# A change to a kernel

A Trainium2 kernel in Tile for eight cores. Each change is traced through the code before it is run; then its result is given, and at the end why.

## The reference

~~~python
import numpy as np
import jax
import jax.numpy as jnp
def _softmax(x, axis=-1):
    return jax.nn.softmax(x, axis=axis)
def _gelu(x):
    return jax.nn.gelu(x, approximate=True)
def _silu(x):
    return jax.nn.silu(x)
def _sigmoid(x):
    return jax.nn.sigmoid(x)
def _layernorm(x, axis=-1, eps=1e-05):
    m = jnp.mean(x, axis=axis, keepdims=True)
    v = jnp.var(x, axis=axis, keepdims=True)
    return (x - m) / jnp.sqrt(v + eps)
def _scatter_add(tgt, idx, src, axis=0):
    return tgt.at[idx].add(src)
def _segment_sum(src, seg, n):
    return jax.ops.segment_sum(src, seg, n)
kernel_name = 'mk_flamingo_gated_d1_seqx_r4_3b7e6b'
def setup_float32(seed: int=0):
    np.random.seed(seed)
    _w = jnp.asarray
    def _rec_inputs():
        import jax
        import jax.numpy as jnp
        _rk = jax.random.key(0)
        x = 7.22e-05 + 1 * jax.random.normal(jax.random.fold_in(_rk, 1), (32, 112, 256), jnp.float32)
        _lenS = 112 - jax.random.randint(jax.random.fold_in(_rk, 7), (32,), 0, max(1, 112 // 4) + 1, jnp.int32)
        _lenS2 = 375 - jax.random.randint(jax.random.fold_in(_rk, 8), (32,), 0, max(1, 375 // 4) + 1, jnp.int32)
        _ctx_1024P = jax.random.normal(jax.random.fold_in(_rk, 11), (32, 16, 256), jnp.float32)
        _ctx_1024c = jax.random.dirichlet(jax.random.fold_in(_rk, 511), 0.3 * jnp.ones((16,), jnp.float32), (32, 375))
        _ctx_1024t = jnp.einsum('bsk,bkd->bsd', _ctx_1024c, _ctx_1024P)
        _ctx_1024t = _ctx_1024t * jax.lax.rsqrt(jnp.mean(jnp.square(_ctx_1024t)) + 1e-12) * 0.953939
        ctx_1024 = 4.13588e-05 + 0.999923 * (_ctx_1024t + 0.3 * jax.random.normal(jax.random.fold_in(_rk, 611), (32, 375, 256), jnp.float32))
        _g = jax.random.normal(jax.random.fold_in(_rk, 9001), (2, 1), jnp.float32)
        _g = jnp.sign(_g) * jnp.maximum(jnp.abs(_g), 1.0) + (_g == 0) * 1.0
        g_xattn = _g[0]
        g_ffn = _g[1]
        return (x, ctx_1024, g_xattn, g_ffn)
    x, ctx_1024, g_xattn, g_ffn = _rec_inputs()
    def _L0_xattn_setup():
        import jax, jax.numpy as jnp
        import numpy as np
        EMB = 256
        HEADS = 16
        HEAD_DIM = EMB // HEADS
        key = jax.random.key(0)
        ks = jax.random.split(key, 11)
        B, S = (4, 512)
        scale = 1.0 / np.sqrt(EMB)
        inp = {'query': jax.random.normal(ks[0], (B, S, EMB), jnp.float32), 'key': jax.random.normal(ks[1], (B, S, EMB), jnp.float32), 'value': jax.random.normal(ks[2], (B, S, EMB), jnp.float32), 'Wq': jax.random.normal(ks[3], (EMB, EMB), jnp.float32) * scale, 'bq': jnp.zeros((EMB,), jnp.float32), 'Wk': jax.random.normal(ks[4], (EMB, EMB), jnp.float32) * scale, 'bk': jnp.zeros((EMB,), jnp.float32), 'Wv': jax.random.normal(ks[5], (EMB, EMB), jnp.float32) * scale, 'bv': jnp.zeros((EMB,), jnp.float32), 'Wo': jax.random.normal(ks[6], (EMB, EMB), jnp.float32) * scale, 'bo': jnp.zeros((EMB,), jnp.float32)}
        return inp
    _L0_xattn_all = _L0_xattn_setup()
    _L0_xattn_in = {k: v for k, v in _L0_xattn_all.items() if k in ('Wq', 'bq', 'Wk', 'bk', 'Wv', 'bv', 'Wo', 'bo')}
    del _L0_xattn_all
    def _L0_ffn_setup():
        import jax, jax.numpy as jnp
        import numpy as np
        B, S, D = (4, 512, 256)
        E, K = (8, 2)
        H = 352
        key = jax.random.key(0)
        kx, kr, k1, k2, k3 = jax.random.split(key, 5)
        s = 0.02
        return {'x': jax.random.normal(kx, (B, S, D), dtype=jnp.float32), 'w_router': jax.random.normal(kr, (E, D), dtype=jnp.float32) * s, 'w1': jax.random.normal(k1, (E, D, H), dtype=jnp.float32) * s, 'w2': jax.random.normal(k2, (E, H, D), dtype=jnp.float32) * s, 'w3': jax.random.normal(k3, (E, D, H), dtype=jnp.float32) * s}
    _L0_ffn_all = _L0_ffn_setup()
    _L0_ffn_in = {k: v for k, v in _L0_ffn_all.items() if k in ('w_router', 'w1', 'w2', 'w3')}
    del _L0_ffn_all
    return {'x': x, 'ctx_1024': ctx_1024, 'g_xattn': g_xattn, 'g_ffn': g_ffn, 'L0_xattn_Wq': _L0_xattn_in['Wq'], 'L0_xattn_bq': _L0_xattn_in['bq'], 'L0_xattn_Wk': _L0_xattn_in['Wk'], 'L0_xattn_bk': _L0_xattn_in['bk'], 'L0_xattn_Wv': _L0_xattn_in['Wv'], 'L0_xattn_bv': _L0_xattn_in['bv'], 'L0_xattn_Wo': _L0_xattn_in['Wo'], 'L0_xattn_bo': _L0_xattn_in['bo'], 'L0_ffn_w_router': _L0_ffn_in['w_router'], 'L0_ffn_w1': _L0_ffn_in['w1'], 'L0_ffn_w2': _L0_ffn_in['w2'], 'L0_ffn_w3': _L0_ffn_in['w3']}
def reference_float32(x, ctx_1024, g_xattn, g_ffn, L0_xattn_Wq, L0_xattn_bq, L0_xattn_Wk, L0_xattn_bk, L0_xattn_Wv, L0_xattn_bv, L0_xattn_Wo, L0_xattn_bo, L0_ffn_w_router, L0_ffn_w1, L0_ffn_w2, L0_ffn_w3):
    import jax
    import jax.numpy as jnp
    def _L0_xattn_ref(query, key, value, Wq, bq, Wk, bk, Wv, bv, Wo, bo):
        import jax, jax.numpy as jnp
        import numpy as np
        EMB = 256
        HEADS = 16
        HEAD_DIM = EMB // HEADS
        B, S, E = query.shape
        H, D = (HEADS, HEAD_DIM)
        def split_heads(x):
            return x.reshape(B, -1, H, D).transpose(0, 2, 1, 3)
        Q = split_heads(query @ Wq + bq)
        K = split_heads(key @ Wk + bk)
        V = split_heads(value @ Wv + bv)
        scores = jnp.einsum('bhqd,bhkd->bhqk', Q, K) / jnp.sqrt(jnp.float32(D))
        attn = jax.nn.softmax(scores, axis=-1)
        out = jnp.einsum('bhqk,bhkd->bhqd', attn, V)
        out = out.transpose(0, 2, 1, 3).reshape(B, S, E)
        return out @ Wo + bo
    def _L0_ffn_ref(x, w_router, w1, w2, w3):
        import jax, jax.numpy as jnp
        import numpy as np
        B, S, D = (4, 512, 256)
        E, K = (8, 2)
        H = 352
        bsz, seqlen, dim = x.shape
        xf = x.reshape(-1, dim)
        scores = jax.nn.softmax(xf @ w_router.T, axis=-1)
        expert_weights, expert_indices = jax.lax.top_k(scores, K)
        h = jax.nn.silu(jnp.einsum('td,edh->eth', xf, w1)) * jnp.einsum('td,edh->eth', xf, w3)
        y = jnp.einsum('eth,ehd->etd', h, w2)
        y_t = jnp.swapaxes(y, 0, 1)
        sel = jnp.take_along_axis(y_t, expert_indices[:, :, None], axis=1)
        out = jnp.sum(expert_weights[:, :, None] * sel, axis=1)
        return out.reshape(bsz, seqlen, dim)
    x = x + jnp.tanh(g_xattn[0]) * _L0_xattn_ref(_layernorm(x, axis=-1), ctx_1024, ctx_1024, L0_xattn_Wq, L0_xattn_bq, L0_xattn_Wk, L0_xattn_bk, L0_xattn_Wv, L0_xattn_bv, L0_xattn_Wo, L0_xattn_bo)
    x = x + jnp.tanh(g_ffn[0]) * _L0_ffn_ref(_layernorm(x, axis=-1), L0_ffn_w_router, L0_ffn_w1, L0_ffn_w2, L0_ffn_w3)
    return x
_drawn_inputs = setup_float32
def setup_float32(seed=0):
    import zlib
    import numpy as np
    out = dict(_drawn_inputs(seed))
    spreads = {'L0_xattn_bq': (0.0, 0.488),
     'L0_xattn_bk': (0.0, 0.8),
     'L0_xattn_bv': (0.0, 0.1),
     'L0_xattn_bo': (0.0, 0.1)}
    factors = {'L0_ffn_w_router': 8.0, 'L0_ffn_w1': 8.0, 'L0_ffn_w2': 8.0, 'L0_ffn_w3': 8.0}
    for name, (base, spread) in spreads.items():
        noise = np.random.default_rng([zlib.crc32(name.encode()), seed]).standard_normal(out[name].shape)
        drawn = base * np.exp(spread * noise) if base else spread * noise
        out[name] = jnp.asarray(drawn.astype(out[name].dtype))
    for name, factor in factors.items():
        out[name] = (out[name] * factor).astype(out[name].dtype)
    return out
def setup_inputs():
    return {k: jnp.asarray(v).astype(jnp.bfloat16) for k, v in setup_float32(0).items()}
def reference(**inputs):
    out = reference_float32(**{k: v.astype(jnp.float32) for k, v in inputs.items()})
    return jax.tree.map(lambda v: v.astype(jnp.bfloat16), out)
~~~

## The kernel

This version passes the check below.

~~~python
from concourse import bass, mybir
F32 = mybir.dt.float32
BF = mybir.dt.bfloat16
F16 = mybir.dt.float16
I32 = mybir.dt.int32
AF = mybir.ActivationFunctionType
OP = mybir.AluOpType
ET = mybir.EngineType
NB, T, D, KT, KP = 4, 112, 256, 3, 125
E, H = 8, 352
def input_shard_spec():
    c = ("core_a", "core_b", "hbm")
    return {"x": (c, None, None), "ctx_1024": (c, None, None)}
def kernel(tc, ins, outs):
    nc = tc.nc
    x, ctx, out = ins["x"], ins["ctx_1024"], outs[0]
    p = "L0_xattn_"
    with (
        tc.sbuf_pool(name="const", bufs=1) as cst,
        tc.sbuf_pool(name="big", bufs=1) as big,
        tc.sbuf_pool(name="work", bufs=2) as wk,
        tc.sbuf_pool(name="small", bufs=4) as sw,
        tc.psum_pool(name="psS", bufs=2) as psS,
        tc.psum_pool(name="psO", bufs=1) as psO,
        tc.psum_pool(name="psM", bufs=3) as psM,
        tc.manual_schedule(engines={ET.PE, ET.Activation, ET.DVE, ET.Pool, ET.SP}),
    ):
        x_sb = [big.tile([T, D], BF, name=f"x_sb{b}") for b in range(NB)]
        ctx_sb = [big.tile([KP, KT, D], BF, name=f"ctx_sb{b}") for b in range(NB)]
        W = {n: cst.tile([128, 2, D], BF, name=n) for n in ("Wk", "Wq", "Wv", "Wo")}
        rows = cst.tile([1, 4, D], BF, name="rows")
        grow = cst.tile([1, 2], BF, name="grow")
        wr_sb = cst.tile([E, D], BF, name="wr_sb")
        w1 = cst.tile([128, E, 2, H], BF, name="w1")
        w3 = cst.tile([128, E, 2, H], BF, name="w3")
        w2 = cst.tile([128, E, 3, D], BF, name="w2")
        def load_w(q, n):
            q.dma_start(out=W[n][:], in_=ins[p + n].rearrange("(k p) c -> p k c", p=128))
        def load_ctx(q, b):
            q.dma_start(out=ctx_sb[b][:], in_=ctx[b].rearrange("(p k) d -> p k d", k=KT))
        load_ctx(nc.sync, 0)
        nc.scalar.dma_start(out=x_sb[0][:], in_=x[0])
        load_w(nc.sync, "Wk")
        load_w(nc.scalar, "Wq")
        for b in range(1, NB):
            nc.sync.dma_start(out=x_sb[b][:], in_=x[b])
        load_w(nc.sync, "Wv")
        load_ctx(nc.sync, 1)
        load_w(nc.sync, "Wo")
        load_ctx(nc.sync, 2)
        load_ctx(nc.sync, 3)
        for e0 in range(0, E, 2):
            es = slice(e0, e0 + 2)
            nc.sync.dma_start(out=w1[:, es], in_=ins["L0_ffn_w1"][es].rearrange("e (k p) h -> p e k h", p=128))
            nc.sync.dma_start(out=w3[:, es], in_=ins["L0_ffn_w3"][es].rearrange("e (k p) h -> p e k h", p=128))
            if e0 % 4 == 0:
                e4 = slice(e0, e0 + 4)
                for k in range(2):
                    nc.sync.dma_start(out=w2[:, e4, k], in_=ins["L0_ffn_w2"][e4, k * 128:(k + 1) * 128].rearrange("e p c -> p e c"))
                nc.sync.dma_start(out=w2[:96, e4, 2], in_=ins["L0_ffn_w2"][e4, 256:352].rearrange("e p c -> p e c"))
        idb = cst.tile([128, 128], BF, name="idb")
        nc.gpsimd.memset(idb[:], 0.0)
        nc.gpsimd.affine_select(out=idb[:], in_=idb[:], compare_op=OP.not_equal, fill=1.0, base=0,
                                pattern=[[-1, 128]], channel_multiplier=1)
        pi = cst.tile([128, 1], I32, name="pi")
        nc.gpsimd.iota(pi[:], pattern=[[0, 1]], base=0, channel_multiplier=1)
        for i, n in enumerate(("bq", "bk")):
            nc.gpsimd.dma_start(out=rows[:, i], in_=ins[p + n].rearrange("(o c) -> o c", o=1))
        def late_small_loads():
            for i, n in enumerate(("bv", "bo")):
                nc.gpsimd.dma_start(out=rows[:, 2 + i], in_=ins[p + n].rearrange("(o c) -> o c", o=1))
            for i, n in enumerate(("g_xattn", "g_ffn")):
                nc.gpsimd.dma_start(out=grow[:, i:i + 1], in_=ins[n].rearrange("(o c) -> o c", o=1))
            nc.gpsimd.dma_start(out=wr_sb[:], in_=ins["L0_ffn_w_router"][:, :])
        onesb = cst.tile([1, 128], BF, name="onesb")
        nc.vector.memset(onesb[:], 1.0)
        onesf = cst.tile([1, T], F32, name="onesf")
        nc.vector.memset(onesf[:], 1.0)
        mhalf = cst.tile([T, NB], F32, name="mhalf")
        nc.vector.memset(mhalf[:], -0.5)
        warm = cst.tile([1, 2], F32, name="warm")
        nc.scalar.activation(warm[:], onesf[:, :2], AF.Exp)
        ctxT = big.tile([128, 2, NB, KT, 128], BF, name="ctxT")
        nc.vector.memset(ctxT[:, :, :, :, KP:], 0.0)
        idh = cst.tile([128, 128], F16, name="idh")
        nc.vector.tensor_copy(idh[:], idb[:])
        nc.vector.tensor_scalar(pi[:], pi[:], 4, 3, OP.arith_shift_right, OP.bitwise_and)
        msk = cst.tile([128, 4], F32, name="msk")
        for v in range(4):
            nc.vector.tensor_scalar(msk[:, v:v + 1], pi[:], float(v), None, OP.is_equal)
        mskq = cst.tile([128, 4], F32, name="mskq")
        nc.vector.tensor_scalar(mskq[:], msk[:], 0.25, None, OP.mult)
        kT = big.tile([128, 2, NB, KT, 128], BF, name="kT")
        V = big.tile([128, NB, KT, 16, 17], BF, name="V")
        qm = [big.tile([128, 2, 4, T], F16, name=f"qm{b}") for b in range(NB)]
        P = [[big.tile([128, 16 * T + 16], BF, name=f"P{i}{k}") for k in range(KT)] for i in range(2)]
        xb = big.tile([T, NB, D], F32, name="xb")
        x1 = big.tile([T, NB, D], F32, name="x1")
        xfT = big.tile([128, 2, NB, T], F16, name="xfT")
        gate = big.tile([T, NB, E], F32, name="gate")
        wrT = cst.tile([128, 2, E], BF, name="wrT")
        mine = big.tile([T, NB, D], BF, name="mine")
        cols = cst.tile([128, 4], F32, name="cols")
        bqm = cst.tile([128, 2, 4], F32, name="bqm")
        tg = cst.tile([128, 2], F32, name="tg")
        def ln_stats(src, n, tag):
            st = wk.tile([T, n, 6], F32, name="st" + tag)
            mv = wk.tile([T, n, 2], F32, name="mv" + tag)
            for i in range(n):
                nc.vector.bn_stats(st[:, i], src[i])
                nc.vector.bn_aggr(mv[:, i], st[:, i])
            rs = wk.tile([T, n], F32, name="rs" + tag)
            nc.gpsimd.tensor_scalar(rs[:], mv[:, :, 1], 1e-5, None, OP.add)
            nc.gpsimd.tensor_tensor(rs[:], rs[:], mhalf[:, :n], OP.pow)
            return mv, rs
        def ln_apply(dst, src, mv, rs, i):
            nc.vector.tensor_scalar(dst, src, mv[:, i, 0:1], rs[:, i:i + 1], OP.subtract, OP.mult)
        def ctx_tr(b):
            for k in range(2):
                cp = psM.tile([128, KT, 128], BF, name="m")
                for t in range(KT):
                    nc.tensor.transpose(cp[:, t, :KP], ctx_sb[b][:, t, k * 128:(k + 1) * 128], idb[:KP, :KP])
                nc.vector.tensor_copy(ctxT[:, k, b, :, :KP], cp[:, :, :KP])
        def k_proj(b, g, act=False):
            kp = psM.tile([128, KT, 128], F32, name="m")
            for k in range(2):
                nc.tensor.matmul(kp[:], lhsT=W["Wk"][:, k, g * 128:(g + 1) * 128], rhs=ctxT[:, k, b], start=k == 0, stop=k == 1)
            if act:
                nc.scalar.activation(kT[:, g, b], kp[:], AF.Identity, bias=cols[:, 2 + g:3 + g])
            else:
                nc.vector.tensor_scalar(kT[:, g, b], kp[:], cols[:, 2 + g:3 + g], None, OP.add)
        def v_proj(b, t):
            vp = psM.tile([128, 16, 16], F32, name="m")
            for k in range(2):
                nc.tensor.matmul(vp[:], lhsT=ctxT[:, k, b, t], rhs=W["Wv"][:, k], start=k == 0, stop=k == 1)
            nc.scalar.activation(V[:, b, t, :, :16], vp[:], AF.Copy)
        def scores(b, t, g):
            s = psS.tile([128, 2, 512], F32, name="s")
            for r in range(2):
                rr = slice(r * 64, r * 64 + 64)
                nc.tensor.matmul(s[:, r, :4 * T], lhsT=kT[rr, g, b, t], rhs=qm[b][rr, g], start=True, stop=True)
            nc.scalar.activation(
                P[b % 2][t][:, g * 8 * T:(g + 1) * 8 * T].rearrange("p (r c) -> p r c", r=2),
                s[:, :, :4 * T], AF.Exp)
        live = {}
        def av(b, t):
            if t == 0:
                live["o", b] = psO.tile([128, 16, 17], F32, name="o")
            o = live["o", b]
            for h in range(16):
                nc.tensor.matmul(o[:, h], lhsT=P[b % 2][t][:KP, h * T:h * T + 128], rhs=V[:KP, b, t, h],
                                 start=(t == 0 and h == 0), stop=t == KT - 1, skip_group_check=True)
            if t == KT - 1:
                rs = sw.tile([T, 16, 1], F32, name="rs")
                nc.vector.reciprocal(rs[:], o[:T, :, 16:17])
                on = wk.tile([T, 16, 16], F16, name="on")
                nc.vector.tensor_tensor(on[:], o[:T, :, :16], rs[:].broadcast_to([T, 16, 16]), OP.mult)
                live["on", b] = on
        def o_tr(b):
            onf = live["on", b][:].rearrange("p h d -> p (h d)")
            op = psM.tile([128, 2, T], F16, name="m")
            for k in range(2):
                nc.tensor.transpose(op[:, k], onf[:, k * 128:(k + 1) * 128], idh[:T, :T])
            oT = wk.tile([128, 2, T], F16, name="oT")
            nc.vector.tensor_copy(oT[:], op[:])
            live["oT", b] = oT
        def o_proj(b):
            oT = live["oT", b]
            ap = psM.tile([T, D], F32, name="m")
            for k in range(2):
                nc.tensor.matmul(ap[:], lhsT=oT[:, k], rhs=W["Wo"][:, k], start=k == 0, stop=k == 1)
            nc.vector.scalar_tensor_tensor(x1[:, b], ap[:], tg[:T, 0:1], xb[:, b], OP.mult, OP.add)
            mv, rs = ln_stats([x1[:, b]], 1, "b")
            xf = wk.tile([T, D], F16, name="xf")
            ln_apply(xf[:], x1[:, b], mv, rs, 0)
            live["xf", b] = xf
        def xf_tr(b):
            xf = live["xf", b]
            fp = psM.tile([128, 2, T], F16, name="m")
            for k in range(2):
                nc.tensor.transpose(fp[:, k], xf[:, k * 128:(k + 1) * 128], idh[:T, :T])
            nc.vector.tensor_copy(xfT[:, :, b], fp[:])
        def router(b):
            lp = psM.tile([T, E], F32, name="m")
            for k in range(2):
                nc.tensor.matmul(lp[:], lhsT=xfT[:, k, b], rhs=wrT[:, k], start=k == 0, stop=k == 1)
            l = sw.tile([T, E], F32, name="l")
            nc.vector.tensor_copy(l[:], lp[:])
            m8 = sw.tile([T, 8], F32, name="m8")
            nc.vector.max(m8[:], l[:])
            nm = sw.tile([T, 1], F32, name="nm")
            nc.vector.tensor_single_scalar(nm[:], m8[:, 0:1], -1.0, OP.mult)
            ex = sw.tile([T, E], F32, name="ex")
            sm = sw.tile([T, 1], F32, name="sm")
            nc.scalar.activation(ex[:], l[:], AF.Exp, bias=nm[:], accum_out=sm[:])
            live["r", b] = l, m8, ex, sm
        def gates(b):
            l, m8, ex, sm = live["r", b]
            nc.vector.reciprocal(sm[:], sm[:])
            nc.vector.tensor_tensor(sm[:], sm[:], tg[:T, 1:2], OP.mult)
            nc.vector.scalar_tensor_tensor(ex[:], l[:], m8[:, 1:2], ex[:], OP.is_ge, OP.mult)
            nc.vector.tensor_scalar(gate[:, b], ex[:], sm[:], None, OP.mult)
        cp = psO.tile([128, 4], F32, name="o")
        for i in range(4):
            nc.tensor.matmul(cp[:, i:i + 1], lhsT=rows[:, i // 2, (i % 2) * 128:(i % 2 + 1) * 128], rhs=onesb[:, :1],
                             start=i == 0, stop=True, skip_group_check=True)
        mv0, rs0 = ln_stats([x_sb[0][:]], 1, "a")
        late_small_loads()
        ctx_tr(0)
        xn0 = wk.tile([T, D], F16, name="xn0")
        ln_apply(xn0[:], x_sb[0][:], mv0, rs0, 0)
        xp = psM.tile([128, 2, T], F16, name="m")
        for k in range(2):
            nc.tensor.transpose(xp[:, k], xn0[:, k * 128:(k + 1) * 128], idh[:T, :T])
        xnT0 = wk.tile([128, 2, T], F16, name="xnT0")
        nc.vector.tensor_copy(cols[:], cp[:])
        nc.vector.tensor_copy(xnT0[:], xp[:])
        for g in range(2):
            nc.vector.tensor_scalar(bqm[:, g], mskq[:], cols[:, g:g + 1], None, OP.mult)
        def q0(g):
            qp = psM.tile([128, T], F32, name="m")
            for k in range(2):
                nc.tensor.matmul(qp[:], lhsT=W["Wq"][:, k, g * 128:(g + 1) * 128], rhs=xnT0[:, k], start=k == 0, stop=k == 1)
            for v in range(4):
                if v < 2:
                    nc.scalar.activation(qm[0][:, g, v], qp[:], AF.Identity, scale=mskq[:, v:v + 1], bias=bqm[:, g, v:v + 1])
                else:
                    nc.vector.tensor_scalar(qm[0][:, g, v], qp[:], mskq[:, v:v + 1], bqm[:, g, v:v + 1], OP.mult, OP.add)
        k_proj(0, 0, act=True)
        q0(0)
        k_proj(0, 1, act=True)
        q0(1)
        def early(j):
            if j == 0:
                for i in range(2):
                    for k in range(KT):
                        nc.gpsimd.memset(P[i][k][:, 16 * T:], 0.0)
                nc.gpsimd.memset(V[:, :, :, :, 16:17], 1.0)
                live["ln"] = ln_stats([x_sb[b][:] for b in range(1, NB)], 3, "c")
                xn = big.tile([T, 3, D], F16, name="xn")
                mv, rs = live["ln"]
                for i in range(3):
                    ln_apply(xn[:, i], x_sb[i + 1][:], mv, rs, i)
                live["xn"] = xn
            elif j == 1:
                xnT = big.tile([128, 2, 3, T], F16, name="xnT")
                for k in range(2):
                    xp = psM.tile([128, 3, T], F16, name="m")
                    for i in range(3):
                        nc.tensor.transpose(xp[:, i], live["xn"][:, i, k * 128:(k + 1) * 128], idh[:T, :T])
                    nc.vector.tensor_copy(xnT[:, k], xp[:])
                live["xnT"] = xnT
            elif j in (2, 3):
                g = j - 2
                qp = psM.tile([128, 3, T], F32, name="m")
                for k in range(2):
                    nc.tensor.matmul(qp[:], lhsT=W["Wq"][:, k, g * 128:(g + 1) * 128], rhs=live["xnT"][:, k], start=k == 0, stop=k == 1)
                q = wk.tile([128, 3, T], F16, name="q")
                nc.vector.tensor_scalar(q[:], qp[:], cols[:, g:g + 1], 0.25, OP.add, OP.mult)
                live["q", g] = q
                for v in range(4):
                    nc.gpsimd.tensor_scalar(qm[1][:, g, v], q[:, 0], msk[:, v:v + 1], None, OP.mult)
                if g == 1:
                    for b in range(2, NB):
                        for gg in range(2):
                            for v in range(4):
                                nc.gpsimd.tensor_scalar(qm[b][:, gg, v], live["q", gg][:, b - 1], msk[:, v:v + 1], None, OP.mult)
            elif j == 4:
                wrp = psM.tile([128, 2, E], BF, name="m")
                for k in range(2):
                    nc.tensor.transpose(wrp[:, k], wr_sb[:, k * 128:(k + 1) * 128], idb[:E, :E])
                nc.vector.tensor_copy(wrT[:], wrp[:])
                cp = psM.tile([128, 4], F32, name="m")
                nc.tensor.matmul(cp[:, :2], lhsT=onesb[:], rhs=grow[:], start=True, stop=True)
                nc.scalar.activation(tg[:], cp[:, :2], AF.Tanh)
                bvc = psM.tile([128, 2], F32, name="m")
                for k in range(2):
                    nc.tensor.matmul(bvc[:, k:k + 1], lhsT=rows[:, 2, k * 128:(k + 1) * 128], rhs=onesb[:, :1],
                                     start=k == 0, stop=True, skip_group_check=True)
                bvs = cst.tile([128, 2], BF, name="bvs")
                nc.vector.tensor_copy(bvs[:], bvc[:])
                live["bvs"] = bvs
            elif j == 5:
                bvs = live["bvs"]
                bp = psM.tile([1, D], F32, name="m")
                for k in range(2):
                    nc.tensor.matmul(bp[:], lhsT=bvs[:, k:k + 1], rhs=W["Wo"][:, k], start=k == 0, stop=k == 1)
                brow = cst.tile([1, D], F32, name="brow")
                nc.vector.tensor_tensor(brow[:], bp[:], rows[:, 3], OP.add)
                live["brow"] = brow
            elif j == 6:
                bb = psM.tile([T, D], F32, name="m")
                nc.tensor.matmul(bb[:], lhsT=onesf[:], rhs=live["brow"][:], start=True, stop=True)
                bbs = cst.tile([T, D], F32, name="bbs")
                nc.vector.tensor_scalar(bbs[:], bb[:], tg[:T, 0:1], None, OP.mult)
                for b in range(NB):
                    nc.gpsimd.tensor_tensor(xb[:, b], bbs[:], x_sb[b][:], OP.add)
        for b in range(NB):
            for j in range(6):
                scores(b, j // 2, j % 2)
                if 6 * b + j <= 6:
                    early(6 * b + j)
                if j < 3:
                    v_proj(b, j)
                if j == 0 and b > 1:
                    router(b - 2)
                if j == 1 and b > 1:
                    gates(b - 2)
                if j == 1 and b:
                    av(b - 1, 2)
                if j == 2 and b:
                    o_tr(b - 1)
                if j == 3:
                    av(b, 0)
                    if b + 1 < NB:
                        ctx_tr(b + 1)
                    if b:
                        o_proj(b - 1)
                if j in (4, 5) and b + 1 < NB:
                    k_proj(b + 1, j - 4)
                if j == 5:
                    av(b, 1)
                    if b:
                        xf_tr(b - 1)
        router(NB - 2)
        every = big.tile([T, 8, NB * D], BF, name="every")
        def hidden(e, bs):
            n = len(bs)
            fs = slice(bs[0], bs[0] + n)
            hs = wk.tile([128, 3, n, T], BF, name="hs")
            for m in range(3):
                mw = min(128, H - m * 128)
                s = psS.tile([128, 2, 512], F32, name="s")
                for i, w in enumerate((w1, w3)):
                    for k in range(2):
                        nc.tensor.matmul(s[:mw, i, :n * T], lhsT=w[:, e, k, m * 128:m * 128 + mw], rhs=xfT[:, k, fs], start=k == 0, stop=k == 1)
                sl = wk.tile([128, n * T], BF, name="sl")
                nc.scalar.activation(sl[:mw], s[:mw, 0, :n * T], AF.Silu)
                nc.vector.tensor_tensor(hs[:mw, m].rearrange("p b t -> p (b t)"), s[:mw, 1, :n * T], sl[:mw], OP.mult)
            return hs
        def project(e, bs, hs):
            for i, b in enumerate(bs):
                y = psM.tile([T, D], F32, name="m")
                for m in range(3):
                    mw = min(128, H - m * 128)
                    nc.tensor.matmul(y[:], lhsT=hs[:mw, m, i], rhs=w2[:mw, e, m], start=m == 0, stop=m == 2)
                dst = mine if e == E - 1 else x1
                nc.vector.scalar_tensor_tensor(dst[:, b], y[:], gate[:, b, e:e + 1], x1[:, b], OP.mult, OP.add)
        tail = [lambda: av(3, 2), lambda: (gates(2), o_tr(3)), lambda: o_proj(3), None, lambda: xf_tr(3),
                lambda: router(3), lambda: gates(3)]
        tail[0]()
        tail[1]()
        tail[2]()
        tail[4]()
        tail[5]()
        tail[6]()
        prev = None
        for bs in ([0, 1], [2, 3]):
            for e in range(E):
                hs = hidden(e, bs)
                if prev:
                    project(*prev)
                prev = (e, bs, hs)
        project(*prev)
        with tc.collective(replica_groups=[list(range(8))], shared_outs=[every[:]], sems=1) as cc:
            (recv,) = cc.sems
            inc = cc.remote_dma_broadcast_einops(every[:], mine[:].rearrange("p b d -> p (b d)"), remote_sem=recv, repeat="R p f -> S p R f")
            cc.wait_inc(recv, inc, acquire=[every[:]])
        nc.sync.dma_start(out=out.rearrange("(r b) t d -> t r b d", r=8), in_=every[:].rearrange("p r (b d) -> p r b d", b=NB))
~~~

## The check

Each version is built for the chip and then run in the instruction-level simulator with its race detector on. The run must end, and the outputs must be finite and agree with the reference within bounds. A version can fail by a data race, a semaphore race, a deadlock, NaN or inf, wrong values, a read of memory that it has not written, or a refusal by the build. The simulator fills memory that was never written with NaN and refuses most reads of bytes that still belong to an earlier tile. Tile gives a tile its slot at its first write; tiles of one tag take their slots in the order in which the code first writes them, while other ready work may be reordered; a deadlock over slots is found when the kernel is built. The race detector takes semaphore waits and drains, with what follows from them, as order. Queue order serves between TensorE's matmuls and transposes, except in the row-tile case below; on another engine it does not order a compute instruction's write after an earlier compute instruction's read, whatever the distance. It also counts as data races, when nothing orders them, two engines on one PSUM bank and 32-partition quadrant, reads included; two matmuls from different row tiles of one tiling mode into one bank and quadrant; and two Pool instructions in which different Q7 cores both read or both write the same 16 partitions, the cores being counted from each operand's start partition. A wait on an engine's compute instruction covers its earlier compute instructions. Most reads of SBUF or PSUM bytes last written under another tensor's name are refused, padding included.

## Change 1, to the kernel above

~~~diff
--- before.py
+++ after.py
@@ -78,6 +78,10 @@
         nc.vector.memset(onesf[:], 1.0)
         mhalf = cst.tile([T, NB], F32, name="mhalf")
         nc.vector.memset(mhalf[:], -0.5)
+        zb = cst.tile([128, 128], BF, name="zb")
+        nc.vector.memset(zb[:], 0.0)
+        ebase = cst.tile([T, E], F32, name="ebase")
+        nc.vector.memset(ebase[:], 2.718281828459045)
         warm = cst.tile([1, 2], F32, name="warm")
         nc.scalar.activation(warm[:], onesf[:, :2], AF.Exp)
         ctxT = big.tile([128, 2, NB, KT, 128], BF, name="ctxT")
@@ -115,12 +119,15 @@
             return mv, rs
         def ln_apply(dst, src, mv, rs, i):
             nc.vector.tensor_scalar(dst, src, mv[:, i, 0:1], rs[:, i:i + 1], OP.subtract, OP.mult)
-        def ctx_tr(b):
+        def ctx_tr(b, act=False):
             for k in range(2):
                 cp = psM.tile([128, KT, 128], BF, name="m")
                 for t in range(KT):
                     nc.tensor.transpose(cp[:, t, :KP], ctx_sb[b][:, t, k * 128:(k + 1) * 128], idb[:KP, :KP])
-                nc.vector.tensor_copy(ctxT[:, k, b, :, :KP], cp[:, :, :KP])
+                if act and k:
+                    nc.scalar.activation(ctxT[:, k, b, :, :KP], cp[:, :, :KP], AF.Copy)
+                else:
+                    nc.vector.tensor_copy(ctxT[:, k, b, :, :KP], cp[:, :, :KP])
         def k_proj(b, g, act=False):
             kp = psM.tile([128, KT, 128], F32, name="m")
             for k in range(2):
@@ -170,7 +177,9 @@
             for k in range(2):
                 nc.tensor.matmul(ap[:], lhsT=oT[:, k], rhs=W["Wo"][:, k], start=k == 0, stop=k == 1)
             nc.vector.scalar_tensor_tensor(x1[:, b], ap[:], tg[:T, 0:1], xb[:, b], OP.mult, OP.add)
-            mv, rs = ln_stats([x1[:, b]], 1, "b")
+            live["ln", b] = ln_stats([x1[:, b]], 1, "b")
+        def xf_apply(b):
+            mv, rs = live["ln", b]
             xf = wk.tile([T, D], F16, name="xf")
             ln_apply(xf[:], x1[:, b], mv, rs, 0)
             live["xf", b] = xf
@@ -188,32 +197,38 @@
             nc.vector.tensor_copy(l[:], lp[:])
             m8 = sw.tile([T, 8], F32, name="m8")
             nc.vector.max(m8[:], l[:])
-            nm = sw.tile([T, 1], F32, name="nm")
-            nc.vector.tensor_single_scalar(nm[:], m8[:, 0:1], -1.0, OP.mult)
             ex = sw.tile([T, E], F32, name="ex")
+            nc.vector.tensor_scalar(ex[:], l[:], m8[:, 0:1], None, OP.subtract)
+            nc.gpsimd.tensor_tensor(ex[:], ebase[:], ex[:], OP.pow)
+            live["r", b] = l, m8, ex
+        def gates(b):
+            l, m8, ex = live["r", b]
             sm = sw.tile([T, 1], F32, name="sm")
-            nc.scalar.activation(ex[:], l[:], AF.Exp, bias=nm[:], accum_out=sm[:])
-            live["r", b] = l, m8, ex, sm
-        def gates(b):
-            l, m8, ex, sm = live["r", b]
+            nc.vector.reduce_sum(sm[:], ex[:], axis=mybir.AxisListType.X)
             nc.vector.reciprocal(sm[:], sm[:])
-            nc.vector.tensor_tensor(sm[:], sm[:], tg[:T, 1:2], OP.mult)
             nc.vector.scalar_tensor_tensor(ex[:], l[:], m8[:, 1:2], ex[:], OP.is_ge, OP.mult)
-            nc.vector.tensor_scalar(gate[:, b], ex[:], sm[:], None, OP.mult)
+            nc.vector.tensor_scalar(gate[:, b], ex[:], sm[:], tg[:T, 1:2], OP.mult, OP.mult)
+        wp = psS.tile([128, 2, 512], F32, name="s")
+        for i in range(24):
+            nc.tensor.matmul(wp[:, 0, :128], lhsT=zb[:], rhs=zb[:], start=True, stop=True)
         cp = psO.tile([128, 4], F32, name="o")
         for i in range(4):
             nc.tensor.matmul(cp[:, i:i + 1], lhsT=rows[:, i // 2, (i % 2) * 128:(i % 2 + 1) * 128], rhs=onesb[:, :1],
                              start=i == 0, stop=True, skip_group_check=True)
         mv0, rs0 = ln_stats([x_sb[0][:]], 1, "a")
-        late_small_loads()
-        ctx_tr(0)
+        for i in range(2):
+            for k in range(KT):
+                nc.gpsimd.memset(P[i][k][:, 16 * T:], 0.0)
+        nc.gpsimd.memset(V[:, :, :, :, 16:17], 1.0)
         xn0 = wk.tile([T, D], F16, name="xn0")
+        ctx_tr(0, act=True)
         ln_apply(xn0[:], x_sb[0][:], mv0, rs0, 0)
+        nc.vector.tensor_copy(cols[:], cp[:])
+        k_proj(0, 0, act=True)
         xp = psM.tile([128, 2, T], F16, name="m")
         for k in range(2):
             nc.tensor.transpose(xp[:, k], xn0[:, k * 128:(k + 1) * 128], idh[:T, :T])
         xnT0 = wk.tile([128, 2, T], F16, name="xnT0")
-        nc.vector.tensor_copy(cols[:], cp[:])
         nc.vector.tensor_copy(xnT0[:], xp[:])
         for g in range(2):
             nc.vector.tensor_scalar(bqm[:, g], mskq[:], cols[:, g:g + 1], None, OP.mult)
@@ -226,23 +241,32 @@
                     nc.scalar.activation(qm[0][:, g, v], qp[:], AF.Identity, scale=mskq[:, v:v + 1], bias=bqm[:, g, v:v + 1])
                 else:
                     nc.vector.tensor_scalar(qm[0][:, g, v], qp[:], mskq[:, v:v + 1], bqm[:, g, v:v + 1], OP.mult, OP.add)
-        k_proj(0, 0, act=True)
         q0(0)
         k_proj(0, 1, act=True)
         q0(1)
+        def q_rest(g):
+            qp = psM.tile([128, 3, T], F32, name="m")
+            for k in range(2):
+                nc.tensor.matmul(qp[:], lhsT=W["Wq"][:, k, g * 128:(g + 1) * 128], rhs=live["xnT"][:, k], start=k == 0, stop=k == 1)
+            q = wk.tile([128, 3, T], F16, name="q")
+            nc.vector.tensor_scalar(q[:], qp[:], cols[:, g:g + 1], 0.25, OP.add, OP.mult)
+            live["q", g] = q
+            for v in range(4):
+                nc.vector.tensor_scalar(qm[1][:, g, v], q[:, 0], msk[:, v:v + 1], None, OP.mult)
+        def q_masks(b, g):
+            for v in range(4):
+                nc.gpsimd.tensor_scalar(qm[b][:, g, v], live["q", g][:, b - 1], msk[:, v:v + 1], None, OP.mult)
         def early(j):
             if j == 0:
-                for i in range(2):
-                    for k in range(KT):
-                        nc.gpsimd.memset(P[i][k][:, 16 * T:], 0.0)
-                nc.gpsimd.memset(V[:, :, :, :, 16:17], 1.0)
+                late_small_loads()
                 live["ln"] = ln_stats([x_sb[b][:] for b in range(1, NB)], 3, "c")
+            elif j == 2:
                 xn = big.tile([T, 3, D], F16, name="xn")
                 mv, rs = live["ln"]
                 for i in range(3):
                     ln_apply(xn[:, i], x_sb[i + 1][:], mv, rs, i)
                 live["xn"] = xn
-            elif j == 1:
+            elif j == 3:
                 xnT = big.tile([128, 2, 3, T], F16, name="xnT")
                 for k in range(2):
                     xp = psM.tile([128, 3, T], F16, name="m")
@@ -250,29 +274,16 @@
                         nc.tensor.transpose(xp[:, i], live["xn"][:, i, k * 128:(k + 1) * 128], idh[:T, :T])
                     nc.vector.tensor_copy(xnT[:, k], xp[:])
                 live["xnT"] = xnT
-            elif j in (2, 3):
-                g = j - 2
-                qp = psM.tile([128, 3, T], F32, name="m")
-                for k in range(2):
-                    nc.tensor.matmul(qp[:], lhsT=W["Wq"][:, k, g * 128:(g + 1) * 128], rhs=live["xnT"][:, k], start=k == 0, stop=k == 1)
-                q = wk.tile([128, 3, T], F16, name="q")
-                nc.vector.tensor_scalar(q[:], qp[:], cols[:, g:g + 1], 0.25, OP.add, OP.mult)
-                live["q", g] = q
-                for v in range(4):
-                    nc.gpsimd.tensor_scalar(qm[1][:, g, v], q[:, 0], msk[:, v:v + 1], None, OP.mult)
-                if g == 1:
-                    for b in range(2, NB):
-                        for gg in range(2):
-                            for v in range(4):
-                                nc.gpsimd.tensor_scalar(qm[b][:, gg, v], live["q", gg][:, b - 1], msk[:, v:v + 1], None, OP.mult)
-            elif j == 4:
+            elif j in (4, 5):
+                q_rest(j - 4)
+            elif j == 6:
                 wrp = psM.tile([128, 2, E], BF, name="m")
                 for k in range(2):
                     nc.tensor.transpose(wrp[:, k], wr_sb[:, k * 128:(k + 1) * 128], idb[:E, :E])
                 nc.vector.tensor_copy(wrT[:], wrp[:])
-                cp = psM.tile([128, 4], F32, name="m")
-                nc.tensor.matmul(cp[:, :2], lhsT=onesb[:], rhs=grow[:], start=True, stop=True)
-                nc.scalar.activation(tg[:], cp[:, :2], AF.Tanh)
+                gp = psM.tile([128, 2], F32, name="m")
+                nc.tensor.matmul(gp[:], lhsT=onesb[:], rhs=grow[:], start=True, stop=True)
+                nc.scalar.activation(tg[:], gp[:], AF.Tanh)
                 bvc = psM.tile([128, 2], F32, name="m")
                 for k in range(2):
                     nc.tensor.matmul(bvc[:, k:k + 1], lhsT=rows[:, 2, k * 128:(k + 1) * 128], rhs=onesb[:, :1],
@@ -280,7 +291,7 @@
                 bvs = cst.tile([128, 2], BF, name="bvs")
                 nc.vector.tensor_copy(bvs[:], bvc[:])
                 live["bvs"] = bvs
-            elif j == 5:
+            elif j == 7:
                 bvs = live["bvs"]
                 bp = psM.tile([1, D], F32, name="m")
                 for k in range(2):
@@ -288,26 +299,31 @@
                 brow = cst.tile([1, D], F32, name="brow")
                 nc.vector.tensor_tensor(brow[:], bp[:], rows[:, 3], OP.add)
                 live["brow"] = brow
-            elif j == 6:
+            elif j == 8:
                 bb = psM.tile([T, D], F32, name="m")
                 nc.tensor.matmul(bb[:], lhsT=onesf[:], rhs=live["brow"][:], start=True, stop=True)
                 bbs = cst.tile([T, D], F32, name="bbs")
                 nc.vector.tensor_scalar(bbs[:], bb[:], tg[:T, 0:1], None, OP.mult)
-                for b in range(NB):
-                    nc.gpsimd.tensor_tensor(xb[:, b], bbs[:], x_sb[b][:], OP.add)
+                live["bbs"] = bbs
+                nc.gpsimd.tensor_tensor(xb[:, 0], bbs[:], x_sb[0][:], OP.add)
+            if j in (6, 7):
+                q_masks(2, j - 6)
+            if j in (12, 13):
+                q_masks(3, j - 12)
+            if j in (10, 11, 14):
+                b = {10: 1, 11: 2, 14: 3}[j]
+                nc.gpsimd.tensor_tensor(xb[:, b], live["bbs"][:], x_sb[b][:], OP.add)
         for b in range(NB):
             for j in range(6):
                 scores(b, j // 2, j % 2)
-                if 6 * b + j <= 6:
-                    early(6 * b + j)
                 if j < 3:
                     v_proj(b, j)
                 if j == 0 and b > 1:
-                    router(b - 2)
-                if j == 1 and b > 1:
-                    gates(b - 2)
+                    xf_apply(b - 2)
                 if j == 1 and b:
                     av(b - 1, 2)
+                if j == 2 and b > 1:
+                    xf_tr(b - 2)
                 if j == 2 and b:
                     o_tr(b - 1)
                 if j == 3:
@@ -316,52 +332,64 @@
                         ctx_tr(b + 1)
                     if b:
                         o_proj(b - 1)
+                    if b > 1:
+                        router(b - 2)
                 if j in (4, 5) and b + 1 < NB:
                     k_proj(b + 1, j - 4)
                 if j == 5:
                     av(b, 1)
-                    if b:
-                        xf_tr(b - 1)
-        router(NB - 2)
+                    if b > 1:
+                        gates(b - 2)
+                early(6 * b + j)
         every = big.tile([T, 8, NB * D], BF, name="every")
-        def hidden(e, bs):
-            n = len(bs)
-            fs = slice(bs[0], bs[0] + n)
-            hs = wk.tile([128, 3, n, T], BF, name="hs")
-            for m in range(3):
-                mw = min(128, H - m * 128)
-                s = psS.tile([128, 2, 512], F32, name="s")
-                for i, w in enumerate((w1, w3)):
+        def pair(parts, bs):
+            n = len(bs) * T
+            fs = slice(bs[0], bs[0] + len(bs))
+            mw = parts[0][2]
+            s = psS.tile([128, 2, 512], F32, name="s")
+            for i, (e, m, mw) in enumerate(parts):
+                for w, c in ((w1, 0), (w3, n)):
                     for k in range(2):
-                        nc.tensor.matmul(s[:mw, i, :n * T], lhsT=w[:, e, k, m * 128:m * 128 + mw], rhs=xfT[:, k, fs], start=k == 0, stop=k == 1)
-                sl = wk.tile([128, n * T], BF, name="sl")
-                nc.scalar.activation(sl[:mw], s[:mw, 0, :n * T], AF.Silu)
-                nc.vector.tensor_tensor(hs[:mw, m].rearrange("p b t -> p (b t)"), s[:mw, 1, :n * T], sl[:mw], OP.mult)
+                        nc.tensor.matmul(s[:mw, i, c:c + n], lhsT=w[:, e, k, m * 128:m * 128 + mw], rhs=xfT[:, k, fs],
+                                         start=k == 0 and c == 0, stop=k == 1, skip_group_check=True)
+            sl = sw.tile([128, 2, n], BF, name="sl")
+            nc.scalar.activation(sl[:mw], s[:mw, :, :n], AF.Silu)
+            hs = sw.tile([128, 2, n], BF, name="hs" if mw == 128 else "hr")
+            nc.vector.tensor_tensor(hs[:mw], s[:mw, :, n:2 * n], sl[:mw], OP.mult)
             return hs
-        def project(e, bs, hs):
+        def project(e, bs, chunks):
+            y = psM.tile([T, 2, D], F32, name="m")
             for i, b in enumerate(bs):
-                y = psM.tile([T, D], F32, name="m")
                 for m in range(3):
                     mw = min(128, H - m * 128)
-                    nc.tensor.matmul(y[:], lhsT=hs[:mw, m, i], rhs=w2[:mw, e, m], start=m == 0, stop=m == 2)
+                    nc.tensor.matmul(y[:, i], lhsT=chunks[m][:mw, i * T:(i + 1) * T], rhs=w2[:mw, e, m],
+                                     start=m == 0 and i == 0, stop=m == 2, skip_group_check=True)
+            for i, b in enumerate(bs):
                 dst = mine if e == E - 1 else x1
-                nc.vector.scalar_tensor_tensor(dst[:, b], y[:], gate[:, b, e:e + 1], x1[:, b], OP.mult, OP.add)
-        tail = [lambda: av(3, 2), lambda: (gates(2), o_tr(3)), lambda: o_proj(3), None, lambda: xf_tr(3),
-                lambda: router(3), lambda: gates(3)]
+                nc.vector.scalar_tensor_tensor(dst[:, b], y[:, i], gate[:, b, e:e + 1], x1[:, b], OP.mult, OP.add)
+        tail = [lambda: av(3, 2), lambda: xf_apply(2), lambda: o_tr(3), lambda: xf_tr(2), lambda: o_proj(3), lambda: router(2), None,
+                lambda: gates(2), lambda: xf_apply(3), lambda: xf_tr(3), lambda: router(3), None, lambda: gates(3)]
+        jobs = []
+        for bs in ([0, 1], [2, 3]):
+            for e in range(0, E, 2):
+                jobs.append(("pair", [(e, 0, 128), (e, 1, 128)], bs))
+                jobs.append(("pair", [(e, 2, 96), (e + 1, 2, 96)], bs))
+                jobs.append(("pair", [(e + 1, 0, 128), (e + 1, 1, 128)], bs))
         tail[0]()
-        tail[1]()
-        tail[2]()
-        tail[4]()
-        tail[5]()
-        tail[6]()
-        prev = None
-        for bs in ([0, 1], [2, 3]):
-            for e in range(E):
-                hs = hidden(e, bs)
-                if prev:
-                    project(*prev)
-                prev = (e, bs, hs)
-        project(*prev)
+        hold = []
+        for i, (_, parts, bs) in enumerate(jobs):
+            h = pair(parts, bs)
+            hold.append((parts, bs, h))
+            if 1 + i < len(tail) and tail[1 + i]:
+                tail[1 + i]()
+            ready = hold[:-1] if i + 1 < len(jobs) else hold
+            if len(ready) >= 2 and ready[-1][0][0][1] == 2:
+                pa, pr = ready[-2][2], ready[-1][2]
+                e = ready[-1][0][0][0]
+                project(e, bs if False else ready[-1][1], [pa[:, 0], pa[:, 1], pr[:, 0]])
+            elif len(ready) >= 3 and ready[-1][0][0][1] == 0 and ready[-2][0][0][1] == 2:
+                pa, pr = ready[-1][2], ready[-2][2]
+                project(ready[-1][0][0][0], ready[-1][1], [pa[:, 0], pa[:, 1], pr[:, 1]])
         with tc.collective(replica_groups=[list(range(8))], shared_outs=[every[:]], sems=1) as cc:
             (recv,) = cc.sems
             inc = cc.remote_dma_broadcast_einops(every[:], mine[:].rearrange("p b d -> p (b d)"), remote_sem=recv, repeat="R p f -> S p R f")
~~~

### Trace

1. Hunks in order.
- Constants `zb` [128,128] BF and `ebase` [T,E] F32.
- `ctx_tr` gains `act`: the k=1 evacuation goes to ScalarE.
- `o_proj` is split; `xf_apply` takes the LN apply through `live["ln", b]`.
- `router` computes e^(l-max) on Pool; `gates` sums with `reduce_sum`.
- 24 warm-up matmuls go into tag "s"; the P/V memsets move up; the prologue is reordered.
- `early` is renumbered and now called for 0..23; `q_rest` and `q_masks` are added.
- The batch loop moves `xf_apply`, `xf_tr`, `router` and `gates`.
- `hidden` becomes `pair` (tags sl, hs, hr in `sw`, 4 slots); `project` uses one [T,2,D] bank; a `jobs`/`hold` loop drives them.

2. Constants and warm-up. `zb` and `ebase` are memset by VectorE before use. `wp` uses a psS slot (two banks); only TensorE writes it and nobody reads it. PSUM totals 2x2 + 1 + 3 = 8 banks; `y` is 2x256x4 = 2048 bytes, exactly one bank. SBUF grows by about 7 KiB against roughly 140 KiB in use, so space is not in question.

3. Prologue. Does `k_proj(0, 0, act=True)` read `cols` before it is written? `nc.vector.tensor_copy(cols[:], cp[:])` now stands directly above it. VectorE order is the ctx copy, `ln_apply`, then `cols`; `ln_apply` waits on Pool's `rs`, which is issued ahead of the moved memsets. ScalarE waits on `cols` only after its own ctx copy. The "m" tiles are written as cp, cp, kp, xp; the fourth needs the first ctx tile evacuated, which VectorE does without waiting on xp. No cycle forms here.

4. `early` producers against consumers, by index 6b+j:
- xn at 2, xnT at 3, q_rest at 4 and 5; `scores(1, ...)` starts at 6.
- `q_masks(2)` at 6 and 7, used at 12; `q_masks(3)` at 12 and 13, used at 18. Tag q has two slots and two tiles ever, so `live["q", g]` keeps its bytes.
- `late_small_loads` at 0, read at 6; tg at 6, bbs at 8. `o_proj(0)` is at 9 and reads xb[:, 0], written at 8. xb1 at 10 against 15, xb2 at 11 against 21, xb3 at 14 against the tail.
Every name is produced first.

5. Router chain. `o_proj(0)` at 9, `xf_apply(0)` at 12, `xf_tr(0)` at 14, `router(0)` at 15, `gates(0)` at 17; batch 1 follows six later, ending at 23. At most one "b" stats pair waits at a time, with two slots. `nc.gpsimd.tensor_tensor(ex[:], ebase[:], ex[:], OP.pow)` has SBUF operands only and the same operand order as the `rs` power, so it gives e^(l-max). `gates` uses F32 pointer scalars `sm` and `tg[:T, 1:2]`, of one dtype, as the VectorE page of the Trainium skill requires of two [P,1] scalars. `reduce_sum` reads `ex` before it is masked, so the denominator covers all 8 experts.

6. Accumulation flags in `pair`. With n=224, bank i holds columns 0..223 (w1) and 224..447 (w3). Only k=0, c=0 starts. Does the w3 group add to stale data? The Trainium skill's PSUM page says the first flag clears the bits of the whole bank over the written quadrants, and a flagless matmul overwrites where the bit is clear. Columns 224.. are therefore overwritten at k=0 and added to at k=1. For 96 rows, quadrants 0-2 are cleared and written alike. `project` does the same: i=0, m=0 clears, and i=1, m=0 overwrites columns 256..511. Both hold.

7. Shapes. `parts` share mw: 128, or 96 for the remainder pair. `hr` is written on [:96] and read through `chunks[m][:mw, ...]` with mw=96. The lhsT slice i*T..(i+1)*T lies inside 224. No unwritten row is read.

8. The `jobs` loop. Each bs gives 4 triples, so 24 jobs: index 3q is A (e, m 0/1), 3q+1 is R (m=2 of e and e+1), 3q+2 is B (e+1, m 0/1).
- i=0, 1: `ready` has 0 and 1 entries; nothing is projected.
- i=2: ready is [A0, R]; the last is R, so project(0).
- i=3: the last is B1 and the one before is R, so project(1).
- i=4: the last is A2 and the one before is B1, both m=0; neither branch fires.
- i=5: R of (2,3), project(2).
Middle: at i=11 the last is index 10, R of (6,7): project(6, [0, 1]). At i=12 the last is index 11: project(7, [0, 1]). `ready[-1][1]` carries the right bs.

9. The last trips. `ready = hold[:-1] if i + 1 < len(jobs) else hold`.
- i=21: last index 20 (B5), project(5, [2, 3]).
- i=22: 23 entries held, ready has 22; the last is index 21 (A6) and before it is B5. Nothing fires.
- i=23: `ready` is all 24; the last is index 23 (B7) and before it is index 22 (R), so the `elif` gives project(7, [2, 3]).
Does index 22 ever stand last in `ready`? The last ready index steps 21, then 23. It never does, and each trip runs at most one branch. project(6, [2, 3]) is therefore never issued.

10. Consequence. x1[:, 2:4] lacks gate*y for expert 6, and `mine` for expert 7 is written from that x1. All of `mine` is still written, so nothing is uninitialised or waiting. The A6 `hs` tile has no reader, and pr[:, 0] of index 22 is unused; neither blocks a slot. Half the batches on every core lose one expert of eight, felt by tokens that picked it in their top two. With FFN weights of spread 0.16, y is of order several units, far above bf16 rounding.

11. Tail placement. tail[1..12] run at i=0..11: `xf_tr(2)` at i=2, `o_proj(3)` at i=3, `xf_tr(3)` at i=8, `gates(3)` at i=11; bs [2,3] starts at i=12 and its first project comes at i=14. Tag hs has 4 slots, and A and B tiles are consumed within two jobs; hr likewise. The order is sound.

12. Weighing. No race, slot cycle, illegal operand or unwritten read emerged from the printed lines. The dropped project(6, [2, 3]) is certain on every schedule and gives finite but wrong rows in batches 2 and 3 of every core. The forecast is a value mismatch.

Verdict before the run: it gives wrong values (chance of passing: 3 in 100).

### Result

The version gave wrong values.

~~~text
AssertionError: relative error 2.416439e-01 > 2e-2
assert 0.24164394613541146 < 0.02
~~~

## Trying a fix

Step 9 found it: `project(6, [2, 3])` is never issued. The reported 2.416439e-01 against 2e-2 is that value mismatch. The last trip must examine both `hold[:-1]` and `hold`, in that order, because expert 7 writes `mine` from the `x1` that expert 6 updates.

~~~diff
--- before.py
+++ after.py
@@ -383,12 +383,12 @@
             if 1 + i < len(tail) and tail[1 + i]:
                 tail[1 + i]()
-            ready = hold[:-1] if i + 1 < len(jobs) else hold
-            if len(ready) >= 2 and ready[-1][0][0][1] == 2:
-                pa, pr = ready[-2][2], ready[-1][2]
-                e = ready[-1][0][0][0]
-                project(e, bs if False else ready[-1][1], [pa[:, 0], pa[:, 1], pr[:, 0]])
-            elif len(ready) >= 3 and ready[-1][0][0][1] == 0 and ready[-2][0][0][1] == 2:
-                pa, pr = ready[-1][2], ready[-2][2]
-                project(ready[-1][0][0][0], ready[-1][1], [pa[:, 0], pa[:, 1], pr[:, 1]])
+            for ready in ([hold[:-1]] if i + 1 < len(jobs) else [hold[:-1], hold]):
+                if len(ready) >= 2 and ready[-1][0][0][1] == 2:
+                    pa, pr = ready[-2][2], ready[-1][2]
+                    e = ready[-1][0][0][0]
+                    project(e, bs if False else ready[-1][1], [pa[:, 0], pa[:, 1], pr[:, 0]])
+                elif len(ready) >= 3 and ready[-1][0][0][1] == 0 and ready[-2][0][0][1] == 2:
+                    pa, pr = ready[-1][2], ready[-2][2]
+                    project(ready[-1][0][0][0], ready[-1][1], [pa[:, 0], pa[:, 1], pr[:, 1]])
         with tc.collective(replica_groups=[list(range(8))], shared_outs=[every[:]], sems=1) as cc:
             (recv,) = cc.sems
~~~

At i=23 the first pass ends at index 22 and issues `project(6, [2, 3])`; the second ends at 23 and issues `project(7, [2, 3])`. Earlier trips keep their single pass, so all 16 projections run once. Indices 21, 22 and 23 still hold their `hs` and `hr` slots, and one more `y` takes a rotating "m" slot with its readers already in order. A smaller value error hidden behind the lost expert is the remaining risk. A pass is expected. Chance of passing: 93 in 100.

The patched version passed the check.

The run confirms that with `[hold[:-1], hold]` on the last trip the values meet the bound; the patched version was not run on a chip. The patch cures the fault: `project(6, [2, 3])` is now issued, ahead of expert 7. It gives up no part of the change. Using `hold[:-1]` on every trip, the last included, and examining the full `hold` once after the loop would serve as well: the last trip would then take index 22, and the examination after the loop index 23.

## Why change 1 failed

A loop that projects one job late must still visit every job once, and on the trip that ends the delay it has two jobs to visit. Before the change, `project(*prev)` after the loop took the one job left over, since each trip handed on exactly one. The rule comes from the code alone, and a chip would execute the same incomplete instruction list and return the same wrong sums.

The trace in hindsight. The forecast was right, by the real cause. Step 9 decided it, and step 10 followed the consequence to rows of batches 2 and 3. Recounted, the 24 jobs, the 4 triples for each batch pair, and the trips at i=11 and i=12 all agree with the code. The patched version leaves the prologue, the `early` schedule, the router on Pool, the packed banks and the tail placement as they were, and it passes, so the doubts closed in steps 3 to 7 and 11 are settled for the check; their behaviour on a chip was not run. Step 10's output size was an estimate; the message confirms that the loss exceeds the bound.

To carry over. When a loop consumes its jobs one trip late and its last trip switches to the full list, write out which index each of the final two trips handles and confirm that every job is handled exactly once.
